# A change to a kernel

A Trainium2 kernel in raw Bass. Each change is traced through the code before it is run; then its result is given, and at the end why.

## The inputs

From the reference program:

~~~python
kernel_name = 'mk_gps_d1_gnn_r32_9f9d51'
~~~

The reference program's inputs, by name, type and shape:

~~~text
x: float32 [625, 512]
src: int32 [10000]
dst: int32 [10000]
edge_attr_8: float32 [10000, 8]
edge_attr_8_n2: float32 [10000, 8]
L0_gnn_Wqkv: float32 [512, 1536]
L0_gnn_bqkv: float32 [1536]
L0_gnn_Wo: float32 [512, 512]
L0_gnn_bo: float32 [512]
L0_gnn_ln1_g: float32 [512]
L0_gnn_ln1_b: float32 [512]
L0_gnn_W1: float32 [512, 2048]
L0_gnn_b1: float32 [2048]
L0_gnn_W2: float32 [2048, 512]
L0_gnn_b2: float32 [512]
L0_gnn_ln2_g: float32 [512]
L0_gnn_ln2_b: float32 [512]
L0_mix_ln1_g: float32 [2, 512]
L0_mix_ln1_b: float32 [2, 512]
L0_mix_ln2_g: float32 [2, 512]
L0_mix_ln2_b: float32 [2, 512]
L0_mix_Wq: float32 [2, 512, 512]
L0_mix_bq: float32 [2, 512]
L0_mix_Wk: float32 [2, 512, 512]
L0_mix_bk: float32 [2, 512]
L0_mix_Wv: float32 [2, 512, 512]
L0_mix_bv: float32 [2, 512]
L0_mix_Wo: float32 [2, 512, 512]
L0_mix_bo: float32 [2, 512]
L0_mix_proj: float32 [2, 256, 64]
L0_mix_W1: float32 [2, 512, 2048]
L0_mix_b1: float32 [2, 2048]
L0_mix_W2: float32 [2, 2048, 512]
L0_mix_b2: float32 [2, 512]
L0_ffn_gate_w: float32 [512, 16]
L0_ffn_gate_b: float32 [16]
L0_ffn_shared_w1: float32 [512, 768]
L0_ffn_shared_b1: float32 [768]
L0_ffn_shared_w2: float32 [384, 512]
L0_ffn_shared_b2: float32 [512]
L0_ffn_shared_act: float32 [5]
L0_ffn_expert_w1: float32 [16, 512, 768]
L0_ffn_expert_b1: float32 [16, 768]
L0_ffn_expert_w2: float32 [16, 384, 512]
L0_ffn_expert_b2: float32 [16, 512]
L0_ffn_expert_act: float32 [16, 5]
~~~

## The kernel

This version passes the check below. Parts that the changes do not touch are left out, as marked.

~~~python
from contextlib import ExitStack
import concourse.bass as bass
from concourse import mybir
ALU = mybir.AluOpType
ACT = mybir.ActivationFunctionType
F32 = mybir.dt.float32
I32 = mybir.dt.int32
U32 = mybir.dt.uint32
AX_X = mybir.AxisListType.X
RMAX = bass.bass_isa.ReduceOp.max
P, T = 125, 5
N = P * T
D, KD = 512, 4
H, DH = 8, 64
FF, FM = 2048, 16
NF = 256
NE, NI, KI = 16, 384, 3
LAYERS = 3
GNN = 2
EDGES = 10000
EB = EDGES // P
EG = 4
PAIRS = N * N
BLOCK = 128
BLOCKS = (2 * N + NE * (BLOCK - 1)) // BLOCK
CHUNKS = [(0, 3), (3, 5)]
QK_NORM = float(DH) ** -0.25
GNN_SCALE = float(D) ** -0.5
EPS_LN = 1e-5
EPS_RF = 1e-4
MASK = -1e30
WSLOTS = 6
WPER = 12
class Ring:
    def __init__(self, banks, filled, drained):
        self.banks, self.filled, self.drained, self.at = banks, filled, drained, {}
    def add(self, job):
        assert job not in self.at, job
        self.at[job] = len(self.at)
        return self.at[job]
    def bank(self, job):
        return self.banks[self.at[job] % len(self.banks)]
    def count(self, job):
        return self.at[job] + 1
def columns(c):
    t0, t1 = CHUNKS[c]
    return t0 * P, t1 * P
def gps_layer(nc, A, out):
    ctx = ExitStack()
    with ctx:
        def sb(name, shape, dt=F32):
            return ctx.enter_context(nc.sbuf_tensor(name, shape, dt))
        def sem(name):
            return ctx.enter_context(nc.semaphore(name))
        pair_table = nc.dram_tensor("pair_table", (PAIRS + 128, H), F32, kind="Internal").ap()
        slot_in = nc.dram_tensor("slot_in", (BLOCKS * BLOCK, D), F32, kind="Internal").ap()
        slot_out = nc.dram_tensor("slot_out", (BLOCKS * BLOCK, D), F32, kind="Internal").ap()
        act_table = nc.dram_tensor("act_table", (NE + 1, 8), F32, kind="Internal").ap()
        XN = sb("XN", [P, T, D])
        MX = sb("MX", [P, T, D])
        ZB = sb("ZB", [128, T * D])
        Z = ZB[0:P, :].rearrange("p (t d) -> p t d", t=T)
        YT = sb("YT", [128, KD, N])
        QK = sb("QK", [128, 2, KD, N])
        V1 = sb("V1", [P, T, H, DH + 1])
        ARENA = sb("ARENA", [128, 10240])
        W = sb("W", [128, WSLOTS, KD * 512])
        ROWB = sb("ROWB", [P, 2, 3, D])
        EXPB = sb("EXPB", [128, 2560])
        TRB = sb("TRB", [128, 2 * 1250])
        PROJ = sb("PROJ", [128, 2, NF])
        KMA = sb("KMA", [P, H])
        spare_i = sb("spare_i", [P, 1], I32)
        spare = sb("spare", [P, 1])
        CTX = sb("CTX", [128, 2, 2, DH + 1])
# ... lines 76 to 79 left out
        COLS = sb("COLS", [128, 120])
# ... lines 81 to 85 left out
        DG = sb("DG", [P, T, 2, H])
        KM = sb("KM", [P, H])
        KMH = sb("KMH", [H, 1])
        KDIAG = sb("KDIAG", [H, H])
        ones = sb("ones", [H, 128])
        NK = sb("NK", [P, T, H])
        QM = sb("QM", [P, H, T])
        NQ = sb("NQ", [P, H, T])
        REC = sb("REC", [P, 2, T])
        src_i = sb("src_i", [P, EB], I32)
        dst_i = sb("dst_i", [P, EB], I32)
        key = sb("key", [P, EB])
        srcf = sb("srcf", [P, EB])
        EA = sb("EA", [P, EB, H])
        EA2 = sb("EA2", [P, EB, H])
        VC = EA2
        before = sb("before", [P, EB])
        idx = sb("idx", [P, EB], U32)
        emax = sb("emax", [P, H])
# ... lines 105 to 110 left out
        PROJR = EXPB[:, 0:512].rearrange("p (l a c d) -> p l a c d", l=2, a=2, c=2)
        VROWS = EXPB[:, 512:640]
        KP = ARENA[0:P, :].rearrange("p (h t m) -> p h t m", h=H, t=T)
        HT = ARENA[:, 0:FM * N].rearrange("p (f n) -> p f n", f=FM)
        SQQ = ZB[:, 0:KD * N].rearrange("p (k n) -> p k n", k=KD)
        SQK = ARENA[:, 0:KD * N].rearrange("p (k n) -> p k n", k=KD)
        QP = [EXPB[0:P, s * 1280:(s + 1) * 1280].rearrange("p (t m) -> p t m", t=T) for s in range(2)]
        QPT = [TRB[:, s * 1250:(s + 1) * 1250] for s in range(2)]
        O = Z
        XAGAIN = QK[0:P].rearrange("p a k n -> p (a k n)")[:, 0:T * D].rearrange("p (t d) -> p t d", t=T)
        QT, KT = QK[:, 0], QK[:, 1]
        PAIRW = [ARENA[0:P, s * 5000:(s + 1) * 5000].rearrange("p (s h) -> p s h", h=H) for s in range(2)]
        TS = [EXPB[0:P, s * 625:(s + 1) * 625] for s in range(4)]
        PT = [TRB[0:P, s * 625:(s + 1) * 625].rearrange("p (s d) -> p s d", s=T) for s in range(2)]
        NEG = [TRB[0:P, 1250 + s * 625:1250 + (s + 1) * 625] for s in range(2)]
        SAME = [EXPB[0:P, s * 500:(s + 1) * 500].rearrange("p (j q) -> p j q", j=EG) for s in range(2)]
        SAMEL = [EXPB[0:P, 1000 + s * 500:1500 + s * 500].rearrange("p (j q) -> p j q", j=EG) for s in range(2)]
        banks = [ctx.enter_context(nc.psum_tensor(f"bank{i}", [128, 512], F32)) for i in range(8)]
        act_filled, act_drained = sem("act_filled"), sem("act_drained")
        vec_filled, vec_drained = sem("vec_filled"), sem("vec_drained")
        RA = Ring(banks[0:4], act_filled, act_drained)
        RV = Ring(banks[4:8], vec_filled, vec_drained)
        vec_step, act_step, pool_step = sem("vec_step"), sem("act_step"), sem("pool_step")
        x_loaded, rows_loaded, rowb_loaded, rowb_again = sem("x_loaded"), sem("rows_loaded"), sem("rowb_loaded"), sem("rowb_again")
        edges_loaded, attrs_loaded = sem("edges_loaded"), sem("attrs_loaded")
# ... lines 136 to 144 left out
        edge_attr_ready, edge_max_part, edge_max_all = sem("edge_attr_ready"), sem("edge_max_part"), sem("edge_max_all")
# ... lines 146 to 150 left out
        WFREE = W[:, :, :].rearrange("p s n -> p (s n)")
        SW1 = WFREE[:, 0:KD * 2 * NI].rearrange("p (k n) -> p k n", k=KD)
        GATEW = WFREE[:, 3072:3136].rearrange("p (k e) -> p k e", k=KD)
        SB1 = WFREE[0:P, 3136:3904]
        QKFREE = QK[:, :, :, :].rearrange("p a k n -> p (a k n)")
        SW2 = QKFREE[:, 2560:4096].rearrange("p (k n) -> p k n", k=KI)
        SB2 = QKFREE[0:P, 4096:4608]
        GATEB = QKFREE[0:P, 4608:4624]
        SACT = QKFREE[0:P, 4624:4632]
        EW1 = [ARENA[:, s * 4608:s * 4608 + 3072].rearrange("p (k n) -> p k n", k=KD) for s in range(2)]
        EW2 = [ARENA[:, s * 4608 + 3072:(s + 1) * 4608].rearrange("p (k n) -> p k n", k=KI) for s in range(2)]
        EB2 = [ARENA[:, 9216 + s * 512:9216 + (s + 1) * 512] for s in range(2)]
        def pair_of(base, size):
            return [WFREE[:, base + s * size:base + (s + 1) * size] for s in range(2)]
        XG, XGT = pair_of(4096, 512), pair_of(5120, 512)
        HB, GC, TE, TET = pair_of(6144, 768), pair_of(7680, 384), pair_of(8448, 384), pair_of(9216, 384)
        EB1, UC = pair_of(9984, 768), pair_of(11520, 384)
        OG = [EXPB[:, s * 512:(s + 1) * 512] for s in range(2)]
        SIG = [EXPB[:, 1024 + s * 384:1408 + s * 384] for s in range(2)]
        EACT = [EXPB[:, 1792 + s * 8:1800 + s * 8] for s in range(2)]
        UPPER, ONESP = ROWB[:, 1, 0, 0:P], ROWB[:, 1, 1, 0:P]
        COUNT_I = ROWB[:, 1, 2, 0:BLOCKS].bitcast(I32)
        COUNT = ROWB[:, 1, 2, 32:32 + BLOCKS]
        THRESH = ROWB[:, 1, 2, 64:69]
        UPTO = ROWB[:, 1, 2, 128:384].rearrange("p (a b) -> p a b", a=NE)
        TR = TRB[0:P, :]
        LOGIT = TR[:, 0:80].rearrange("p (t e) -> p t e", t=T)
        LMAX, LSUM = TR[:, 80:85], TR[:, 85:90]
        TOP = TR[:, 96:136].rearrange("p (t e) -> p t e", t=T)
        TOPI = TR[:, 136:176].bitcast(U32).rearrange("p (t e) -> p t e", t=T)
        TOPF = TR[:, 176:186].rearrange("p (t c) -> p t c", t=T)
        CW = TR[:, 186:196].rearrange("p (t c) -> p t c", t=T)
        PICK = TR[:, 256:416].rearrange("p (t c e) -> p t c e", t=T, c=2)
        PICKED = TR[:, 416:496].rearrange("p (t e) -> p t e", t=T)
        RANK = TR[:, 512:608].rearrange("p (t e) -> p t e", t=T + 1)
        NBLK, UPBLK, BASE = TR[:, 608:624], TR[:, 624:640], TR[:, 640:656]
        CMP = TR[:, 1024:1024 + 400]
        SLOTF = TR[:, 656:666]
        SLOT = TR[:, 672:682].bitcast(U32)
        BLKF = TR[:, 704:729]
        BLKE = TR[:, 736:761].bitcast(I32)
        GOT = ARENA[0:P, 0:T * 2 * D].rearrange("p (t c d) -> p t c d", t=T, c=2)
        PRM = sb("PRM", [NE + 1, 8])
        PRMT = sb("PRMT", [NE + 1, 4])
        prm_in, prm_step_a, prm_step_d, prm_done, prm_stored = sem("prm_in"), sem("prm_step_a"), sem("prm_step_d"), sem("prm_done"), sem("prm_stored")
        ffn_w_loaded, ffn_b_loaded, count_ready, tiles_ready = sem("ffn_w_loaded"), sem("ffn_b_loaded"), sem("count_ready"), sem("tiles_ready")
        logits_ready, gate_exp, picked_ready, routed, slots_filled = sem("logits_ready"), sem("gate_exp"), sem("picked_ready"), sem("routed"), sem("slots_filled")
        sgate_ready, ssig_ready, ste_ready = sem("sgate_ready"), sem("ssig_ready"), sem("ste_ready")
        w1_loaded, w2_loaded = [sem(f"w1_loaded{s}") for s in range(2)], [sem(f"w2_loaded{s}") for s in range(2)]
        prm_loaded, xg_loaded = [sem(f"prm_loaded{s}") for s in range(2)], [sem(f"xg_loaded{s}") for s in range(2)]
        stored = [sem(f"stored{s}") for s in range(2)]
        xt_filled, xgt_ready, h_filled, h_drained = sem("xt_filled"), sem("xgt_ready"), sem("h_filled"), sem("h_drained")
        g_ready, u_ready, gu_ready, sig_ready, te_ready, tt_filled, tet_ready = sem("g_ready"), sem("u_ready"), sem("gu_ready"), sem("sig_ready"), sem("te_ready"), sem("tt_filled"), sem("tet_ready")
        o_filled, o_drained, gathered, y_ready, y_stored = sem("o_filled"), sem("o_drained"), sem("gathered"), sem("y_ready"), sem("y_stored")
        XT_BANK, H_BANK, TT_BANK, O_BANK = [banks[0], banks[1]], [banks[2:4], banks[4:6]], banks[6], banks[7]
        def run_blocks(engine, step):
            for b in range(3):
                step(b, b // 2, b % 2)
            with engine.Fori(1, (BLOCKS - 3) // 2) as i:
                step(2 * i + 1, i, 1)
                step(2 * i + 2, i + 1, 0)
            for b in range(2 * ((BLOCKS - 3) // 2) + 1, BLOCKS + 1):
                step(b, b // 2, b % 2)
# ... lines 214 to 222 left out
        def col(name, L, k):
            c = col_at[name, L] + k
            return COLS[:, c:c + 1]
        def weight(chunk):
            return W[:, chunk % WSLOTS, :].rearrange("p (k n) -> p k n", k=KD)
        def pair_columns(L, t):
            return t * P, (t + 1) * P
        block = ctx.enter_context(nc.Block())
        @block.tensor
        def _(pe):
            seen = {}
            def wait(s, n):
                if seen.get(s.name, 0) < n:
                    pe.wait_ge(s, n)
                    seen[s.name] = n
            def bank_for(ring, job):
                n = ring.add(job)
                if n >= 4:
                    wait(ring.drained, n - 3)
                return ring.bank(job)
            def ready(ring, job):
                wait(ring.drained, ring.count(job))
            def chunk_loaded(c):
                wait(w_loaded[c % WSLOTS], 16 * (c // WSLOTS + 1))
            def transposes(tag, L, src):
                for c, (t0, t1) in enumerate(CHUNKS):
                    for k in range(KD):
                        ring = RV if k % 2 == 0 else RA
                        b = bank_for(ring, (tag, L, c, k))
                        for t in range(t0, t1):
                            ins = pe.transpose(b[:, (t - t0) * P:(t - t0 + 1) * P],
                                               src[:, t, k * 128:(k + 1) * 128], ident[0:P, 0:P])
                        ins.then_inc(ring.filled, 1)
            def column_form_ready(tag, L):
                ready(RV, (tag, L, 1, 2))
                ready(RA, (tag, L, 1, 3))
            def rows_product(ring, job, chunk, t):
                b = bank_for(ring, job)
                for k in range(KD):
                    ins = pe.matmul(b[0:P, :], YT[:, k, t * P:(t + 1) * P], weight(chunk)[:, k, :],
                                    start=(k == 0), stop=(k == KD - 1))
                ins.then_inc(ring.filled, 1)
# ... lines 265 to 273 left out
            def edge_group(g):
                b = bank_for(RV, ("keys", g))
                wait(edge_exp_ready, 1)
                for j in range(EG):
                    ins = pe.transpose(b[0:P, j * P:(j + 1) * P], key[:, g * EG + j:g * EG + j + 1].to_broadcast([P, P]),
                                       ident[0:P, 0:P])
                ins.then_inc(vec_filled, 1)
            def edge_sums(g):
                b = bank_for(RV, ("sums", g))
                ready(RV, ("keys", g))
                for j in range(EG):
                    ins = pe.matmul(b[0:P, j * H:(j + 1) * H], SAME[g % 2][:, j, :], EA[:, g * EG + j, :],
                                    start=True, stop=True)
                ins.then_inc(vec_filled, 1)
# ... lines 288 to 321 left out
                    def features(tag, x, h, tp):
                        b = bank_for(RA, (tag, L, h, tp))
                        r0 = 64 * (h % 2)
                        for t in range(2 * tp, min(2 * tp + 2, T)):
                            ins = pe.matmul(b[0:P, (t - 2 * tp) * NF:(t - 2 * tp + 1) * NF],
                                            x[r0:r0 + DH, h // 2, t * P:(t + 1) * P],
                                            PROJ[r0:r0 + DH, L % 2, :], start=True, stop=True)
                        ins.then_inc(act_filled, 1)
                    def q_features(h):
                        for tp in range(3):
                            features("qd", QT, h, tp)
                    def attend(h):
                        ready(RV, ("qt", L, h, 2))
                        ready(RV, ("ctx", L, h))
                        b = bank_for(RV, ("o", L, h))
                        for t in range(T):
                            for mh in range(2):
                                blk = mh * T + t
                                ins = pe.matmul(b[0:P, t * (DH + 1):(t + 1) * (DH + 1)],
                                                QPT[h % 2][:, blk * P:(blk + 1) * P], CTX[:, h % 2, mh, :],
                                                start=(mh == 0), stop=(mh == 1))
                        ins.then_inc(vec_filled, 1)
# ... lines 344 to 381 left out
                    def scores(i):
                        dt, h = divmod(i, H)
                        r0 = 64 * (h % 2)
                        for c in range(2):
                            n0, n1 = columns(c)
                            b = bank_for(RV, ("s", i, c))
                            pe.matmul(b[0:P, 0:n1 - n0], KT[r0:r0 + DH, h // 2, dt * P:(dt + 1) * P],
                                      QT[r0:r0 + DH, h // 2, n0:n1], start=True, stop=True).then_inc(vec_filled, 1)
                    def probs_turned(i):
                        wait(p_ready, i + 1)
                        for j in range(2):
                            b = bank_for(RA, ("pt", i, j))
                            for s in range(4 * j, min(4 * j + 4, T)):
                                ins = pe.transpose(b[0:P, (s - 4 * j) * P:(s - 4 * j + 1) * P],
                                                   TS[i % 4][:, s * P:(s + 1) * P], ident[0:P, 0:P])
                            ins.then_inc(act_filled, 1)
                    def gather_messages(i):
                        ready(RA, ("pt", i, 1))
                        b = bank_for(RV, ("agg", i))
                        for s in range(T):
                            ins = pe.matmul(b[0:P, 0:DH], PT[i % 2][:, s, :], V1[:, s, i % H, 0:DH],
                                            start=(s == 0), stop=(s == T - 1))
                        ins.then_inc(vec_filled, 1)
# ... lines 405 to 460 left out
            def shared_hidden(t):
                for half in range(2):
                    b = bank_for(RV, ("sh", t, half))
                    for k in range(KD):
                        ins = pe.matmul(b[0:P, 0:NI], YT[:, k, t * P:(t + 1) * P], SW1[:, k, half * NI:(half + 1) * NI],
                                        start=(k == 0), stop=(k == KD - 1))
                    ins.then_inc(vec_filled, 1)
# ... lines 468 to 491 left out
            def turn_tokens(b, j, s):
                pe.wait_ge(xg_loaded[s], 16 * (j + 1))
                if not (isinstance(b, int) and b < 2):
                    pe.wait_ge(xgt_ready, b - 1)
                for k in range(KD):
                    ins = pe.transpose(XT_BANK[s][:, k * 128:(k + 1) * 128], XG[s][:, k * 128:(k + 1) * 128], ident[:, :])
                ins.then_inc(xt_filled, 1)
            def hidden(b, j, s):
                pe.wait_ge(w1_loaded[s], 16 * (j + 1))
                pe.wait_ge(xgt_ready, b + 1)
                if not (isinstance(b, int) and b < 2):
                    pe.wait_ge(h_drained, b - 1)
                for half in range(2):
                    for k in range(KD):
                        ins = pe.matmul(H_BANK[s][half][:, 0:NI], XGT[s][:, k * 128:(k + 1) * 128],
                                        EW1[s][:, k, half * NI:(half + 1) * NI], start=(k == 0), stop=(k == KD - 1))
                ins.then_inc(h_filled, 1)
            def output(b, j, s):
                pe.wait_ge(te_ready, b + 1)
                if not (isinstance(b, int) and b < 1):
                    pe.wait_ge(tet_ready, b)
                for k in range(KI):
                    ins = pe.transpose(TT_BANK[:, k * 128:(k + 1) * 128], TE[s][:, k * 128:(k + 1) * 128], ident[:, :])
                ins.then_inc(tt_filled, 1)
                pe.wait_ge(tet_ready, b + 1)
                pe.wait_ge(w2_loaded[s], 32 * (j + 1))
                if not (isinstance(b, int) and b < 1):
                    pe.wait_ge(o_drained, b)
                for k in range(KI):
                    ins = pe.matmul(O_BANK[:, :], TET[s][:, k * 128:(k + 1) * 128], EW2[s][:, k, :], start=(k == 0), stop=(k == KI - 1))
                ins.then_inc(o_filled, 1)
            def step(b, j, s):
                last = isinstance(b, int) and b >= BLOCKS
                if isinstance(b, int) and b == 0:
                    turn_tokens(0, 0, 0)
                if not last:
                    hidden(b, j, s)
                    if not (isinstance(b, int) and b == BLOCKS - 1):
                        turn_tokens(b + 1, j + s, 1 - s)
                if not (isinstance(b, int) and b == 0):
                    output(b - 1, j - 1 + s, 1 - s)
            run_blocks(pe, step)
        @block.sync
        def _(sp):
# ... lines 536 to 571 left out
            for c in range(WPER * LAYERS):
# ... lines 573 to 577 left out
                if c == WPER * GNN + 8:
                    sp.wait_ge(vec_filled, RV.count(("s", T * H - 1, 1)))
                    sp.dma_start(XAGAIN, x_rows).then_inc(x_again, 16)
            ring, job = chunk_last[WPER * GNN + 7]
            sp.wait_ge(ring.filled, ring.count(job))
            sp.dma_start(SW1, A["L0_ffn_shared_w1"].rearrange("(k p) n -> p k n", p=128)).then_inc(ffn_w_loaded, 16)
            sp.dma_start(GATEW, A["L0_ffn_gate_w"].rearrange("(k p) n -> p k n", p=128)).then_inc(ffn_w_loaded, 16)
            sp.dma_start(SW2, A["L0_ffn_shared_w2"].rearrange("(k p) n -> p k n", p=128)).then_inc(ffn_w_loaded, 16)
            sp.dma_start(SB1, A["L0_ffn_shared_b1"].partition_broadcast(P)).then_inc(ffn_b_loaded, 16)
            sp.dma_start(SB2, A["L0_ffn_shared_b2"].partition_broadcast(P)).then_inc(ffn_b_loaded, 16)
            sp.dma_start(GATEB, A["L0_ffn_gate_b"].partition_broadcast(P)).then_inc(ffn_b_loaded, 16)
            sp.wait_ge(prm_stored, 16)
            sp.dma_start(SACT, act_table[NE].partition_broadcast(P)).then_inc(ffn_b_loaded, 16)
            def step(b, j, s):
                if isinstance(b, int) and b >= BLOCKS:
                    return
                first = isinstance(b, int) and b < 2
                e = sp.value_load(BLKE[0:1, bass.ds(b, 1)], min_val=0, max_val=NE - 1)
                if not first:
                    sp.wait_ge(h_filled, b - 1)
                sp.dma_start(EW1[s], A["L0_ffn_expert_w1"][bass.ds(e, 1)].rearrange("o (k p) n -> p (o k) n", p=128)).then_inc(w1_loaded[s], 16)
                if not first:
                    sp.wait_ge(xt_filled, b - 1)
                sp.dma_start(XG[s], slot_in[bass.ds(b * BLOCK, BLOCK), :]).then_inc(xg_loaded[s], 16)
                if not first:
                    sp.wait_ge(te_ready, b - 1)
                sp.dma_start(EB1[s], A["L0_ffn_expert_b1"][bass.ds(e, 1)].rearrange("o n -> (o n)").partition_broadcast(128)).then_inc(prm_loaded[s], 16)
                sp.dma_start(EACT[s], act_table[bass.ds(e, 1)].rearrange("o n -> (o n)").partition_broadcast(128)).then_inc(prm_loaded[s], 16)
                if not first:
                    sp.wait_ge(o_drained, b - 1)
                sp.dma_start(EW2[s], A["L0_ffn_expert_w2"][bass.ds(e, 1)].rearrange("o (k p) n -> p (o k) n", p=128)).then_inc(w2_loaded[s], 16)
                sp.dma_start(EB2[s], A["L0_ffn_expert_b2"][bass.ds(e, 1)].rearrange("o n -> (o n)").partition_broadcast(128)).then_inc(w2_loaded[s], 16)
            sp.wait_ge(routed, 1)
            sp.wait_ge(slots_filled, 16 * 2 * T)
            sp.wait_ge(vec_drained, RV.count(("so", T - 1)))
            run_blocks(sp, step)
            for t in range(T):
# ... lines 615 to 618 left out
        def _(pool):
            nc.gpsimd.memset(ident[:, :], 0.0).then_inc(pool_step, 1)
            nc.gpsimd.memset(lower[:, :], 1.0).then_inc(pool_step, 1)
            nc.gpsimd.memset(ones[:, :], 1.0).then_inc(pool_step, 1)
            pool.wait_ge(pool_step, 3)
            nc.gpsimd.affine_select(out=ident[:, :], in_=ident[:, :], compare_op=ALU.not_equal, fill=1.0, base=0,
# ... lines 625 to 654 left out
            for dt in range(T):
# ... lines 656 to 659 left out
                pool.dma_start(PAIRW[dt % 2], pair_table[dt * P * N:(dt + 1) * P * N, :].rearrange("(p s) h -> p s h", p=P))\
                    .then_inc(pairw_loaded[dt % 2], 16)
            pool.wait_ge(vec_drained, RV.count(("x2", 1, T - 1)))
            nc.gpsimd.iota(COUNT_I, pattern=[[1, BLOCKS]], base=0, channel_multiplier=0).then_inc(count_ready, 1)
            nc.gpsimd.memset(UPPER, 1.0).then_inc(pool_step, 1)
            nc.gpsimd.memset(ONESP, 1.0).then_inc(pool_step, 1)
            pool.wait_ge(pool_step, 8)
            nc.gpsimd.affine_select(out=UPPER, in_=UPPER, compare_op=ALU.is_gt, fill=0.0, base=0,
                                    pattern=[[1, P]], channel_multiplier=-1).then_inc(tiles_ready, 1)
            pool.wait_ge(slots_zeroed, 16 * BLOCKS)
            pool.wait_ge(routed, 1)
            for t in range(T):
                for c in range(2):
                    pool.indirect_dma_start(out=slot_in[:, :], out_offset=bass.IndirectOffsetOnAxis(ap=SLOT[:, 2 * t + c:2 * t + c + 1], axis=0),
                                            in_=Z[:, t, :], in_offset=None).then_inc(slots_filled, 16)
            def step(b, j, s):
                if isinstance(b, int) and b == 0:
                    return
                b, j, s = b - 1, j - 1 + s, 1 - s
                pool.wait_ge(o_drained, b + 1)
                pool.dma_start(slot_out[bass.ds(b * BLOCK, BLOCK), :], OG[s]).then_inc(stored[s], 16)
            run_blocks(pool, step)
            pool.wait_ge(stored[0], 16 * ((BLOCKS + 1) // 2))
            pool.wait_ge(stored[1], 16 * (BLOCKS // 2))
            for t in range(T):
                for c in range(2):
                    pool.indirect_dma_start(out=GOT[:, t, c, :], out_offset=None, in_=slot_out[:, :],
                                            in_offset=bass.IndirectOffsetOnAxis(ap=SLOT[:, 2 * t + c:2 * t + c + 1], axis=0)).then_inc(gathered, 16)
        @block.scalar
        def _(act):
            seen = {}
            steps = [0]
            def wait(s, n):
                if seen.get(s.name, 0) < n:
                    act.wait_ge(s, n)
                    seen[s.name] = n
            drained = [0]
            def fill_of(job):
                assert RA.at[job] == drained[0], (job, drained[0])
                drained[0] += 1
                wait(act_filled, RA.count(job))
                return RA.bank(job)
            def std(n):
                wait(var_ready, n + 1)
                nc.scalar.activation(sd[:, :], mv[:, :, 1], ACT.Sqrt, bias=eps_ln[0:P, :]).then_inc(std_ready, 1)
# ... lines 705 to 742 left out
                    def q_exp(h):
                        wait(qbias_ready, H * L + h + 1)
                        if h >= 2:
                            wait(vec_filled, RV.count(("qt", L, h - 2, 2)))
                        for tp in range(3):
                            b = fill_of(("qd", L, h, tp))
                            for t in range(2 * tp, min(2 * tp + 2, T)):
                                ins = nc.scalar.activation(QP[h % 2][:, t, :], b[0:P, (t - 2 * tp) * NF:(t - 2 * tp + 1) * NF],
                                                           ACT.Exp, bias=NQ[:, h, t:t + 1])
                            ins.then_inc(act_drained, 1)
                    def k_exp(h):
                        wait(kbias_ready, L + 1)
                        for t in range(T):
                            ins = nc.scalar.activation(KP[:, h, t, :], KP[:, h, t, :], ACT.Exp, bias=NK[:, t, h:h + 1])
                        ins.then_inc(kexp_done, 1)
# ... lines 758 to 800 left out
            for t in range(T):
# ... lines 802 to 805 left out
                if t >= 2:
                    wait(vec_filled, RV.count(("so", t - 2)))
                nc.scalar.copy(TET[s].rearrange("p (k n) -> p k n", k=KI)[:, :, 0:P], b[:, 0:KI * P].rearrange("p (k n) -> p k n", k=KI))\
                    .then_inc(act_drained, 1)
            def take_tokens(b, s):
                act.wait_ge(xt_filled, b + 1)
                if not (isinstance(b, int) and b < 2):
                    act.wait_ge(h_filled, b - 1)
                nc.scalar.copy(XGT[s], XT_BANK[s][:, :]).then_inc(xgt_ready, 1)
            def step(b, j, s):
                last = isinstance(b, int) and b >= BLOCKS
                if isinstance(b, int) and b == 0:
                    take_tokens(0, 0)
                if not last and not (isinstance(b, int) and b == BLOCKS - 1):
                    take_tokens(b + 1, 1 - s)
                if not (isinstance(b, int) and b == 0):
                    act.wait_ge(tt_filled, b)
                    if not (isinstance(b, int) and b < 3):
                        act.wait_ge(o_filled, b - 2)
                    nc.scalar.copy(TET[1 - s], TT_BANK[:, 0:NI]).then_inc(tet_ready, 1)
                if not last:
                    act.wait_ge(g_ready, b + 1)
                    nc.scalar.activation(SIG[s], GC[s], ACT.Sigmoid, scale=EACT[s][:, 0:1]).then_inc(sig_ready, 1)
            act.wait_ge(vec_drained, RV.count(("so", T - 1)))
            run_blocks(act, step)
        @block.vector
        def _(dve):
# ... lines 833 to 835 left out
            V = nc.vector
            def wait(s, n):
                if seen.get(s.name, 0) < n:
                    dve.wait_ge(s, n)
                    seen[s.name] = n
            def then(ins):
                steps[0] += 1
                ins.then_inc(vec_step, 1)
                dve.wait_ge(vec_step, steps[0])
            def fill_of(job):
                assert RV.at[job] == drained[0], (job, drained[0])
                drained[0] += 1
                wait(vec_filled, RV.count(job))
                return RV.bank(job)
            def stats(src, t):
                then(V.bn_stats(st[:, t, :], src[:, t, :]))
                return V.bn_aggr(mv[:, t, :], st[:, t, :])
            def normalize(n, src, dst, ready):
                wait(std_ready, n + 1)
                then(V.reciprocal(rstd[:, :], sd[:, :]))
                for t in range(T):
                    V.tensor_scalar(dst[:, t, :], src[:, t, :], mv[:, t, 0:1], rstd[:, t:t + 1], ALU.subtract, ALU.mult)\
                        .then_inc(ready, 1)
            def norm(n, src, dst, ready):
                for t in range(T):
                    ins = stats(src, t)
                ins.then_inc(var_ready, 1)
                normalize(n, src, dst, ready)
            def from_column_form(tag, L):
                for c in range(2):
                    n0, n1 = columns(c)
                    for k in (0, 2):
                        b = fill_of((tag, L, c, k))
                        if tag in ("y1", "y2"):
                            name = "ln1" if tag == "y1" else "ln2"
                            V.tensor_scalar(YT[:, k, n0:n1], b[:, 0:n1 - n0], col(name + "_g", L, k), col(name + "_b", L, k),
                                            ALU.mult, ALU.add).then_inc(vec_drained, 1)
                        else:
                            V.tensor_copy(YT[:, k, n0:n1], b[:, 0:n1 - n0]).then_inc(vec_drained, 1)
            V.memset(eps_ln[:, :], EPS_LN).then_inc(vec_step, 1)
            V.memset(neg1[:, :], -1.0).then_inc(vec_step, 1)
            V.memset(halves[:, :], 0.0).then_inc(vec_step, 1)
            V.memset(V1[:, :, :, DH:DH + 1], 1.0).then_inc(vec_step, 1)
            steps[0] = 4
            dve.wait_ge(vec_step, 4)
            V.memset(halves[0:64, 0:1], 0.5).then_inc(vec_step, 1)
            steps[0] = 5
            then(V.memset(halves[64:128, 1:2], 0.5))
# ... lines 884 to 890 left out
            c0 = col_at["bk", 0]
            V.tensor_scalar(COLS[:, c0:c0 + 2 * KD], COLS[:, c0:c0 + 2 * KD], QK_NORM, None, ALU.mult).then_inc(kcol_ready, 1)
            wait(xn_ready, T)
            wait(consts_ready, 1)
            then(V.tensor_copy(spare[:, :], spare_i[:, :]))
            wait(edges_loaded, 32)
            V.tensor_copy(key[:, :], dst_i[:, :]).then_inc(vec_step, 1)
            steps[0] += 1
            then(V.tensor_copy(srcf[:, :], src_i[:, :]))
            then(V.scalar_tensor_tensor(out=key[:, :], in0=key[:, :], scalar=float(N), in1=srcf[:, :], op0=ALU.mult, op1=ALU.add))
            wait(attrs_loaded, 32)
            then(V.tensor_tensor(EA[:, :, :], EA[:, :, :], EA2[:, :, :], ALU.add))
            V.tensor_reduce(emax[:, :], EA[:, :, :].rearrange("p j h -> p h j"), AX_X, ALU.max).then_inc(edge_max_part, 1)
            def edge_same(g):
                b = fill_of(("keys", g))
                rows = b[0:P, 0:EG * P].rearrange("p (j q) -> p j q", j=EG)
                V.tensor_tensor(SAME[g % 2], rows, key[:, g * EG:(g + 1) * EG].unsqueeze(2).to_broadcast([P, EG, P]),
                                ALU.is_equal).then_inc(vec_drained, 1)
                wait(vec_drained, drained[0])
                then(V.tensor_tensor(SAMEL[g % 2], SAME[g % 2], lower[:, :].unsqueeze(1).to_broadcast([P, EG, P]), ALU.mult))
                V.tensor_reduce(before[:, g * EG:(g + 1) * EG], SAMEL[g % 2], AX_X, ALU.add).then_inc(vec_step, 1)
                steps[0] += 1
            def edge_take(g):
                b = fill_of(("sums", g))
                V.tensor_copy(VC[:, g * EG:(g + 1) * EG, :], b[0:P, 0:EG * H].rearrange("p (j h) -> p j h", j=EG))\
                    .then_inc(vec_drained, 1)
            for L in range(LAYERS):
# ... lines 918 to 928 left out
                resid = V.tensor_tensor(dst[:, :, :], src[:, :, :], ROWB[:, L % 2, 1, :].unsqueeze(1).to_broadcast([P, T, D]), ALU.add)
                resid.then_inc(vec_step, 1)
                steps[0] += 1
                resid_step = steps[0]
                from_column_form("y1", L)
                for m in range(KD):
                    for c in range(2):
                        n0, n1 = columns(c)
                        b = fill_of(("q", L, m, c))
                        V.tensor_scalar(QT[:, m, n0:n1], b[:, 0:n1 - n0], col("bq", L, m), QK_NORM if L != GNN else GNN_SCALE,
                                        ALU.add, ALU.mult).then_inc(vec_drained, 1)
                for t in range(T):
                    b = fill_of(("v", L, t))
                    V.tensor_tensor(V1[:, t, :, 0:DH], b[0:P, :].rearrange("p (h d) -> p h d", h=H),
                                    ROWB[:, L % 2, 0, :].rearrange("p (h d) -> p h d", h=H), ALU.add).then_inc(vec_drained, 1)
                if L != GNN:
                    b = fill_of(("diag", L))
                    V.tensor_copy(DG[:, :, :, :], b[0:P, 0:T * 2 * H].rearrange("p (t q h) -> p t q h", t=T, q=2)).then_inc(vec_drained, 1)
                    for h in range(H):
                        wait(act_drained, RA.count(("kd", L, h, 2)))
                        V.tensor_reduce(KM[:, h:h + 1], KP[:, h, :, :], mybir.AxisListType.XY, ALU.max).then_inc(kmax_part, 1)
                    def q_max(h):
                        for tp in range(3):
                            job = ("qd", L, h, tp)
                            wait(act_filled, RA.count(job))
                            n = min(2, T - 2 * tp)
                            V.tensor_reduce(QM[:, h, 2 * tp:2 * tp + n],
                                            RA.bank(job)[0:P, 0:n * NF].rearrange("p (t m) -> p t m", m=NF), AX_X, ALU.max)\
                                .then_inc(vec_step, 1)
                            steps[0] += 1
                        dve.wait_ge(vec_step, steps[0])
                        V.scalar_tensor_tensor(out=NQ[:, h, :], in0=QM[:, h, :], scalar=-1.0, in1=DG[:, :, 0, h],
                                               op0=ALU.mult, op1=ALU.subtract).then_inc(qbias_ready, 1)
                    wait(vec_drained, drained[0])
                    q_max(0)
# ... lines 964 to 974 left out
                    def take_o(h):
                        b = fill_of(("o", L, h))
                        o = b[0:P, 0:T * (DH + 1)].rearrange("p (t e) -> p t e", t=T)
                        then(V.reciprocal(REC[:, h % 2, :], o[:, :, DH]))
                        V.tensor_tensor(O[:, :, h * DH:(h + 1) * DH], o[:, :, 0:DH],
                                        REC[:, h % 2, :].unsqueeze(2).to_broadcast([P, T, DH]), ALU.mult).then_inc(vec_drained, 1)
# ... lines 981 to 1111 left out
            def shared_te(t):
                s = t % 2
                wait(ssig_ready, t + 1)
                if t >= 2:
                    wait(act_filled, RA.count(("st", t - 2)))
                V.scalar_tensor_tensor(out=TE[s][0:P], in0=UC[s][0:P], scalar=SACT[:, 1:2], in1=SIG[s][0:P], op0=ALU.mult, op1=ALU.mult)\
                    .then_inc(ste_ready, 1)
# ... lines 1119 to 1161 left out
            then(V.tensor_reduce(BLKF, cb, AX_X, ALU.add))
            V.tensor_scalar(BLKE, BLKF, float(NE - 1), None, ALU.min).then_inc(routed, 1)
            then(V.tensor_tensor(MX[:, :, :], XN[:, :, :], SB2.unsqueeze(1).to_broadcast([P, T, D]), ALU.add))
            shared_te(0)
# ... lines 1166 to 1171 left out
            def step(b, j, s):
                last = isinstance(b, int) and b >= BLOCKS
                if not last:
                    dve.wait_ge(h_filled, b + 1)
                    dve.wait_ge(prm_loaded[s], 32 * (j + 1))
                    V.tensor_tensor(HB[s][:, 0:NI], H_BANK[s][0][:, 0:NI], EB1[s][:, 0:NI], ALU.add)
                    V.tensor_tensor(HB[s][:, NI:2 * NI], H_BANK[s][1][:, 0:NI], EB1[s][:, NI:2 * NI], ALU.add).then_inc(h_drained, 1)
                    dve.wait_ge(h_drained, b + 1)
                    gu = HB[s].rearrange("p (n c) -> p n c", c=2)
                    V.tensor_scalar(GC[s], gu[:, :, 0], EACT[s][:, 3:4], EACT[s][:, 5:6], ALU.min, ALU.max).then_inc(g_ready, 1)
                    V.tensor_scalar(UC[s], gu[:, :, 1], EACT[s][:, 4:5], EACT[s][:, 6:7], ALU.min, ALU.max).then_inc(u_ready, 1)
                    dve.wait_ge(g_ready, b + 1)
                    dve.wait_ge(u_ready, b + 1)
                    V.scalar_tensor_tensor(out=UC[s], in0=UC[s], scalar=EACT[s][:, 2:3], in1=GC[s], op0=ALU.add, op1=ALU.mult).then_inc(gu_ready, 1)
                if not (isinstance(b, int) and b == 0):
                    q = 1 - s
                    dve.wait_ge(o_filled, b)
                    dve.wait_ge(w2_loaded[q], 32 * (j + s))
                    if not (isinstance(b, int) and b < 3):
                        dve.wait_ge(stored[q], 16 * (j + s - 1))
                    V.tensor_tensor(OG[q], O_BANK[:, :], EB2[q], ALU.add).then_inc(o_drained, 1)
                if not last:
                    dve.wait_ge(sig_ready, b + 1)
                    dve.wait_ge(gu_ready, b + 1)
                    if not (isinstance(b, int) and b < 2):
                        dve.wait_ge(tt_filled, b - 1)
                    V.scalar_tensor_tensor(out=TE[s], in0=UC[s], scalar=EACT[s][:, 1:2], in1=SIG[s], op0=ALU.mult, op1=ALU.mult).then_inc(te_ready, 1)
            run_blocks(dve, step)
            dve.wait_ge(gathered, 16 * 2 * T)
            for t in range(T):
                then(V.scalar_tensor_tensor(out=MX[:, t, :], in0=GOT[:, t, 0, :], scalar=CW[:, t, 0:1], in1=MX[:, t, :], op0=ALU.mult, op1=ALU.add))
                V.scalar_tensor_tensor(out=MX[:, t, :], in0=GOT[:, t, 1, :], scalar=CW[:, t, 1:2], in1=MX[:, t, :], op0=ALU.mult, op1=ALU.add)\
                    .then_inc(y_ready, 1)
_OUTS = [((625, 512), "float32")]
def kernel(**inputs):
# ... lines 1207 to 1212 left out
    for name in inputs:
        a = _np.ascontiguousarray(inputs[name])
        arrays[f"in_{name}_dram"] = a
        aps[name] = nc.dram_tensor(f"in_{name}_dram", a.shape, _mybir.dt.from_np(a.dtype), kind="ExternalInput").ap()
    outs = [nc.dram_tensor(f"out_{i}_dram", shape, _mybir.dt.from_np(_np.dtype(dtype)), kind="ExternalOutput").ap()
# ... lines 1218 to 1223 left out
~~~

## The check

Each version is built for the chip and then run in the instruction-level simulator with its race detector on. The run must end, and the outputs must be finite and agree with the reference within bounds. A version can fail by a data race, a semaphore race, a deadlock, NaN or inf, wrong values, a read of memory that it has not written, or a refusal by the build. The simulator fills memory that was never written with NaN and refuses most reads of bytes that still belong to an earlier tile.

## Change 1, to the kernel above

~~~diff
--- before.py
+++ after.py
@@ -159,15 +159,16 @@
         SACT = QKFREE[0:P, 4624:4632]
         EW1 = [ARENA[:, s * 4608:s * 4608 + 3072].rearrange("p (k n) -> p k n", k=KD) for s in range(2)]
         EW2 = [ARENA[:, s * 4608 + 3072:(s + 1) * 4608].rearrange("p (k n) -> p k n", k=KI) for s in range(2)]
-        EB2 = [ARENA[:, 9216 + s * 512:9216 + (s + 1) * 512] for s in range(2)]
         def pair_of(base, size):
             return [WFREE[:, base + s * size:base + (s + 1) * size] for s in range(2)]
         XG, XGT = pair_of(4096, 512), pair_of(5120, 512)
         HB, GC, TE, TET = pair_of(6144, 768), pair_of(7680, 384), pair_of(8448, 384), pair_of(9216, 384)
-        EB1, UC = pair_of(9984, 768), pair_of(11520, 384)
+        UC = pair_of(11520, 384)
+        ROW1 = [QKFREE[0:1, s * 1288:(s + 1) * 1288] for s in range(2)]
+        ROWS = [WFREE[:, 9984:9984 + 1288], QKFREE[:, 2576:2576 + 1288]]
+        EB1, EB2, EACT = [r[:, 0:768] for r in ROWS], [r[:, 768:1280] for r in ROWS], [r[:, 1280:1288] for r in ROWS]
         OG = [EXPB[:, s * 512:(s + 1) * 512] for s in range(2)]
         SIG = [EXPB[:, 1024 + s * 384:1408 + s * 384] for s in range(2)]
-        EACT = [EXPB[:, 1792 + s * 8:1800 + s * 8] for s in range(2)]
         UPPER, ONESP = ROWB[:, 1, 0, 0:P], ROWB[:, 1, 1, 0:P]
         COUNT_I = ROWB[:, 1, 2, 0:BLOCKS].bitcast(I32)
         COUNT = ROWB[:, 1, 2, 32:32 + BLOCKS]
@@ -197,8 +198,9 @@
         logits_ready, gate_exp, picked_ready, routed, slots_filled = sem("logits_ready"), sem("gate_exp"), sem("picked_ready"), sem("routed"), sem("slots_filled")
         sgate_ready, ssig_ready, ste_ready = sem("sgate_ready"), sem("ssig_ready"), sem("ste_ready")
         w1_loaded, w2_loaded = [sem(f"w1_loaded{s}") for s in range(2)], [sem(f"w2_loaded{s}") for s in range(2)]
-        prm_loaded, xg_loaded = [sem(f"prm_loaded{s}") for s in range(2)], [sem(f"xg_loaded{s}") for s in range(2)]
+        row_loaded, xg_loaded = [sem(f"row_loaded{s}") for s in range(2)], [sem(f"xg_loaded{s}") for s in range(2)]
         stored = [sem(f"stored{s}") for s in range(2)]
+        rows_spread = sem("rows_spread")
         xt_filled, xgt_ready, h_filled, h_drained = sem("xt_filled"), sem("xgt_ready"), sem("h_filled"), sem("h_drained")
         g_ready, u_ready, gu_ready, sig_ready, te_ready, tt_filled, tet_ready = sem("g_ready"), sem("u_ready"), sem("gu_ready"), sem("sig_ready"), sem("te_ready"), sem("tt_filled"), sem("tet_ready")
         o_filled, o_drained, gathered, y_ready, y_stored = sem("o_filled"), sem("o_drained"), sem("gathered"), sem("y_ready"), sem("y_stored")
@@ -514,7 +516,7 @@
                     ins = pe.transpose(TT_BANK[:, k * 128:(k + 1) * 128], TE[s][:, k * 128:(k + 1) * 128], ident[:, :])
                 ins.then_inc(tt_filled, 1)
                 pe.wait_ge(tet_ready, b + 1)
-                pe.wait_ge(w2_loaded[s], 32 * (j + 1))
+                pe.wait_ge(w2_loaded[s], 16 * (j + 1))
                 if not (isinstance(b, int) and b < 1):
                     pe.wait_ge(o_drained, b)
                 for k in range(KI):
@@ -594,19 +596,16 @@
                 first = isinstance(b, int) and b < 2
                 e = sp.value_load(BLKE[0:1, bass.ds(b, 1)], min_val=0, max_val=NE - 1)
                 if not first:
+                    sp.wait_ge(xt_filled, b - 1)
+                sp.dma_start(XG[s], slot_in[bass.ds(b * BLOCK, BLOCK), :]).then_inc(xg_loaded[s], 16)
+                if not first:
                     sp.wait_ge(h_filled, b - 1)
                 sp.dma_start(EW1[s], A["L0_ffn_expert_w1"][bass.ds(e, 1)].rearrange("o (k p) n -> p (o k) n", p=128)).then_inc(w1_loaded[s], 16)
                 if not first:
-                    sp.wait_ge(xt_filled, b - 1)
-                sp.dma_start(XG[s], slot_in[bass.ds(b * BLOCK, BLOCK), :]).then_inc(xg_loaded[s], 16)
-                if not first:
-                    sp.wait_ge(te_ready, b - 1)
-                sp.dma_start(EB1[s], A["L0_ffn_expert_b1"][bass.ds(e, 1)].rearrange("o n -> (o n)").partition_broadcast(128)).then_inc(prm_loaded[s], 16)
-                sp.dma_start(EACT[s], act_table[bass.ds(e, 1)].rearrange("o n -> (o n)").partition_broadcast(128)).then_inc(prm_loaded[s], 16)
-                if not first:
-                    sp.wait_ge(o_drained, b - 1)
-                sp.dma_start(EW2[s], A["L0_ffn_expert_w2"][bass.ds(e, 1)].rearrange("o (k p) n -> p (o k) n", p=128)).then_inc(w2_loaded[s], 16)
-                sp.dma_start(EB2[s], A["L0_ffn_expert_b2"][bass.ds(e, 1)].rearrange("o n -> (o n)").partition_broadcast(128)).then_inc(w2_loaded[s], 16)
+                    sp.wait_ge(rows_spread, b - 1)
+                sp.dma_start(ROW1[s][:, 0:2 * NI], A["L0_ffn_expert_b1"][bass.ds(e, 1)]).then_inc(row_loaded[s], 16)
+                sp.dma_start(ROW1[s][:, 2 * NI:2 * NI + D], A["L0_ffn_expert_b2"][bass.ds(e, 1)]).then_inc(row_loaded[s], 16)
+                sp.dma_start(ROW1[s][:, 2 * NI + D:], act_table[bass.ds(e, 1)]).then_inc(row_loaded[s], 16)
             sp.wait_ge(routed, 1)
             sp.wait_ge(slots_filled, 16 * 2 * T)
             sp.wait_ge(vec_drained, RV.count(("so", T - 1)))
@@ -673,12 +672,17 @@
                     pool.indirect_dma_start(out=slot_in[:, :], out_offset=bass.IndirectOffsetOnAxis(ap=SLOT[:, 2 * t + c:2 * t + c + 1], axis=0),
                                             in_=Z[:, t, :], in_offset=None).then_inc(slots_filled, 16)
             def step(b, j, s):
-                if isinstance(b, int) and b == 0:
-                    return
-                b, j, s = b - 1, j - 1 + s, 1 - s
-                pool.wait_ge(o_drained, b + 1)
-                pool.dma_start(slot_out[bass.ds(b * BLOCK, BLOCK), :], OG[s]).then_inc(stored[s], 16)
+                if not (isinstance(b, int) and b >= BLOCKS):
+                    pool.wait_ge(row_loaded[s], 48 * (j + 1))
+                    if not (isinstance(b, int) and b < 2):
+                        pool.wait_ge(o_drained, b - 1)
+                    nc.gpsimd.partition_broadcast(ROWS[s], ROW1[s], 128).then_inc(rows_spread, 1)
+                if not (isinstance(b, int) and b < 2):
+                    pool.dma_start(slot_out[bass.ds((b - 2) * BLOCK, BLOCK), :], OG[s]).then_inc(stored[s], 16)
+            pool.wait_ge(vec_drained, RV.count(("so", T - 1)))
             run_blocks(pool, step)
+            pool.wait_ge(o_drained, BLOCKS)
+            pool.dma_start(slot_out[(BLOCKS - 1) * BLOCK:BLOCKS * BLOCK, :], OG[(BLOCKS - 1) % 2]).then_inc(stored[(BLOCKS - 1) % 2], 16)
             pool.wait_ge(stored[0], 16 * ((BLOCKS + 1) // 2))
             pool.wait_ge(stored[1], 16 * (BLOCKS // 2))
             for t in range(T):
@@ -814,6 +818,12 @@
                 nc.scalar.copy(XGT[s], XT_BANK[s][:, :]).then_inc(xgt_ready, 1)
             def step(b, j, s):
                 last = isinstance(b, int) and b >= BLOCKS
+                if not last:
+                    e = act.value_load(BLKE[0:1, bass.ds(b, 1)], min_val=0, max_val=NE - 1)
+                    if not (isinstance(b, int) and b < 2):
+                        act.wait_ge(o_filled, b - 1)
+                    act.dma_start(EW2[s], A["L0_ffn_expert_w2"][bass.ds(e, 1)].rearrange("o (k p) n -> p (o k) n", p=128))\
+                        .then_inc(w2_loaded[s], 16)
                 if isinstance(b, int) and b == 0:
                     take_tokens(0, 0)
                 if not last and not (isinstance(b, int) and b == BLOCKS - 1):
@@ -826,6 +836,7 @@
                 if not last:
                     act.wait_ge(g_ready, b + 1)
                     nc.scalar.activation(SIG[s], GC[s], ACT.Sigmoid, scale=EACT[s][:, 0:1]).then_inc(sig_ready, 1)
+            act.wait_ge(routed, 1)
             act.wait_ge(vec_drained, RV.count(("so", T - 1)))
             run_blocks(act, step)
         @block.vector
@@ -893,14 +904,6 @@
             wait(xn_ready, T)
             wait(consts_ready, 1)
             then(V.tensor_copy(spare[:, :], spare_i[:, :]))
-            wait(edges_loaded, 32)
-            V.tensor_copy(key[:, :], dst_i[:, :]).then_inc(vec_step, 1)
-            steps[0] += 1
-            then(V.tensor_copy(srcf[:, :], src_i[:, :]))
-            then(V.scalar_tensor_tensor(out=key[:, :], in0=key[:, :], scalar=float(N), in1=srcf[:, :], op0=ALU.mult, op1=ALU.add))
-            wait(attrs_loaded, 32)
-            then(V.tensor_tensor(EA[:, :, :], EA[:, :, :], EA2[:, :, :], ALU.add))
-            V.tensor_reduce(emax[:, :], EA[:, :, :].rearrange("p j h -> p h j"), AX_X, ALU.max).then_inc(edge_max_part, 1)
             def edge_same(g):
                 b = fill_of(("keys", g))
                 rows = b[0:P, 0:EG * P].rearrange("p (j q) -> p j q", j=EG)
@@ -941,6 +944,15 @@
                     b = fill_of(("v", L, t))
                     V.tensor_tensor(V1[:, t, :, 0:DH], b[0:P, :].rearrange("p (h d) -> p h d", h=H),
                                     ROWB[:, L % 2, 0, :].rearrange("p (h d) -> p h d", h=H), ALU.add).then_inc(vec_drained, 1)
+                if L == 0:
+                    wait(edges_loaded, 32)
+                    V.tensor_copy(key[:, :], dst_i[:, :]).then_inc(vec_step, 1)
+                    steps[0] += 1
+                    then(V.tensor_copy(srcf[:, :], src_i[:, :]))
+                    then(V.scalar_tensor_tensor(out=key[:, :], in0=key[:, :], scalar=float(N), in1=srcf[:, :], op0=ALU.mult, op1=ALU.add))
+                    wait(attrs_loaded, 32)
+                    then(V.tensor_tensor(EA[:, :, :], EA[:, :, :], EA2[:, :, :], ALU.add))
+                    V.tensor_reduce(emax[:, :], EA[:, :, :].rearrange("p j h -> p h j"), AX_X, ALU.max).then_inc(edge_max_part, 1)
                 if L != GNN:
                     b = fill_of(("diag", L))
                     V.tensor_copy(DG[:, :, :, :], b[0:P, 0:T * 2 * H].rearrange("p (t q h) -> p t q h", t=T, q=2)).then_inc(vec_drained, 1)
@@ -1173,7 +1185,7 @@
                 last = isinstance(b, int) and b >= BLOCKS
                 if not last:
                     dve.wait_ge(h_filled, b + 1)
-                    dve.wait_ge(prm_loaded[s], 32 * (j + 1))
+                    dve.wait_ge(rows_spread, b + 1)
                     V.tensor_tensor(HB[s][:, 0:NI], H_BANK[s][0][:, 0:NI], EB1[s][:, 0:NI], ALU.add)
                     V.tensor_tensor(HB[s][:, NI:2 * NI], H_BANK[s][1][:, 0:NI], EB1[s][:, NI:2 * NI], ALU.add).then_inc(h_drained, 1)
                     dve.wait_ge(h_drained, b + 1)
@@ -1186,7 +1198,6 @@
                 if not (isinstance(b, int) and b == 0):
                     q = 1 - s
                     dve.wait_ge(o_filled, b)
-                    dve.wait_ge(w2_loaded[q], 32 * (j + s))
                     if not (isinstance(b, int) and b < 3):
                         dve.wait_ge(stored[q], 16 * (j + s - 1))
                     V.tensor_tensor(OG[q], O_BANK[:, :], EB2[q], ALU.add).then_inc(o_drained, 1)
~~~

### Trace

1. Hunks in order.
   - Aliases: `EB2` leaves ARENA, `EACT` leaves EXPB and `EB1` is narrowed. New names are `ROW1` (QKFREE partition 0, columns 0:2576) and `ROWS` (WFREE 9984:11272 and QKFREE 2576:3864). `EB1`/`EB2`/`EACT` become slices of `ROWS`.
   - Semaphores: `prm_loaded` becomes `row_loaded`, and `rows_spread` is new.
   - Tensor engine: the `w2_loaded` wait goes from 32 to 16 per use.
   - Sync step: XG goes first, then EW1, then three one-partition row loads. EW2 leaves.
   - Pool step: wait rows, wait `o_drained`, broadcast, then store block b-2. The last block's store follows the loop.
   - Scalar step: reads BLKE and issues EW2; a `routed` wait is added before the loop.
   - Vector: edge preparation moves into L == 0. The HB wait becomes `rows_spread`, and the `w2_loaded` wait before OG goes.

2. Loop bounds. N = 625, so `BLOCKS` = (1250 + 16*127)//128 = 3282//128 = 25, which fits `BLKF = TR[:, 704:729]`. `run_blocks` gives b = 0, 1, 2. With (25-3)//2 = 11, the Fori takes i = 1..10, b = 3..22. The tail `range(23, 26)` gives 23, 24, 25. The trip b = 25 exists on every engine and drains the pipeline.

3. Do the new slices collide? `ROW1[0]` is 0:1288, `ROW1[1]` 1288:2576, `ROWS[1]` 2576:3864, all disjoint. Each row is 768 + 512 + 8 = 1288 wide, which matches the slices. They cover SW2 (2560:4096) but not SB2 (4096:4608) or SACT (4624:4632). SW2's readers are the "so" products; sync and pool both wait `vec_drained` for ("so", T-1) before writing. XAGAIN's readers are partly left out, so no finding is taken from them. `ROWS[0]` ends at 11272, below UC at 11520.

4. Row loading. Sync, b = 2: `sp.wait_ge(rows_spread, b - 1)` = 1, so block 0's broadcast has read `ROW1[0]`. Pool, b = 2, j = 1: `row_loaded[0]` >= 96, three loads of 16 twice. A third set of increments waits for `rows_spread` 3, so no early increment can fill the count. This respects the Trainium skill's DMA page: only the full count means that the data landed. For b = 24, j = 12: 48*13 = 624, again thirteen triples.

5. Broadcast overwrite. Pool, b = 3, slot 1, waits `o_drained` >= 2, so OG of block 1 has read `EB2[1]`. Could `EB1[1]`/`EACT[1]` of block 1 still be in use? OG(1) waited `o_filled` 2, which needs `te_ready` 2, the TE operation of block 1. That in turn waited `sig_ready` and `gu_ready`, so every reader is ordered. GpSimd touches only SBUF here.

6. EW2 on the scalar queue. Its BLKE read follows `act.wait_ge(routed, 1)`, and `routed` is raised by the instruction that writes BLKE. At b = 2, `o_filled` >= 1 means output(0) is done with `EW2[0]`. The tensor engine waits `w2_loaded[0]` >= 16*(j+1), one load per use, and a later load cannot begin before that output. The removed DVE wait guarded `EB2`, which DVE now knows through `rows_spread` from its preceding step.

7. Is there a cycle? Scalar step b waits `o_filled` b-1, raised in tensor step b-1 by output(b-2). That needs `tet_ready` b-1 (scalar step b-1), `te_ready` b-1 (DVE step b-2), EW2 of b-2 (scalar step b-2) and `o_drained` b-2 (DVE step b-2). The tokens turned before it, for b, need only sync step b's first load. DVE step b waits pool step b, which waits OG(b-2) in DVE step b-1. These edges close no cycle; no deadlock.

8. Moved edge preparation. key and EA are now produced after the L = 0 V products. The group users sit under GNN, and `edge_max_part` follows once. The pool side that waits on it is left out. The edge reads keep `edges_loaded` and `attrs_loaded`, and each dependent read follows a `then`. No fault shows in the printed lines.

9. Stores of OG. In the old step every store was preceded by `pool.wait_ge(o_drained, b + 1)` for its own block. The new step stores block b-2, needing `o_drained` >= b-1, and the only such wait is nested under `if not (isinstance(b, int) and b >= BLOCKS):`.
   - b = 2: waits `o_drained` 1, stores block 0. Ordered.
   - b = 12: waits 11, stores block 10. Ordered.
   - b = 24: waits 23, stores block 22 from `OG[0]`. Ordered.
   - b = 25: the guard is false, so there is no wait. The second `if` is true, so `slot_out` block 23 is stored from `OG[1]`, needing `o_drained` 24.

10. Does anything else order that store? Pool's last value seen is 23. After the broadcast for b = 24 it issues the block 22 store and then the block 23 store. `pool.wait_ge(o_drained, BLOCKS)` comes after it.
    DVE writes `OG[1]` for block 23 in step 24. That step opens with `dve.wait_ge(rows_spread, b + 1)` = 25, raised by that very broadcast. Before OG it then runs the adds, the clamps and the UC operation. So the DVE write begins only after the broadcast, just where pool becomes free to issue the DMA, and no semaphore joins them. The DMA may read the old block 21 contents.
    DVE's own wait at b = 24 is `stored[1]` >= 16*(12+0-1) = 176, met by the eleven stores of blocks 1..21. It does not cover the twelfth, block 23.

11. Side effect. The twelfth store's increments of `stored[1]` may arrive around DVE's wait for 176. The eleventh store was issued one pool step earlier, so mixing is possible though less direct. If the stale row survived, block 23's routed tokens would also get wrong values wherever that block is used.

12. Ranking. The unordered read of `OG[1]` by the b = 25 store against the DVE write is present on every schedule. The semaphore mix and the wrong values are its consequences. The other rearrangements close on their waits. The forecast is a data race on `OG[1]` in the drain trip.

Verdict before the run: it fails with a data race (chance of passing: 4 in 100).

### Result

The version failed with a semaphore race.

~~~text
SemaphoreRace: DVE (I-7663) waits for semaphore $176 stored1 >= 176, which can be met by Pool (I-4434) (incremented it to 176) and also by Pool (I-4439) (incremented it to 192): on hardware the wait may pass after either.
~~~

## Trying a fix

Steps 9 to 11 found it. I-7663 is DVE's `stored[1]` wait for 176 at b = 24; I-4434 is the block 21 store, I-4439 the unguarded block 23 store, reaching 192. Trip 25 must wait `o_drained` 24, so that wait must leave the broadcast guard.

~~~diff
--- before.py
+++ after.py
@@ -673,8 +673,8 @@
                                             in_=Z[:, t, :], in_offset=None).then_inc(slots_filled, 16)
             def step(b, j, s):
+                if not (isinstance(b, int) and b < 2):
+                    pool.wait_ge(o_drained, b - 1)
                 if not (isinstance(b, int) and b >= BLOCKS):
                     pool.wait_ge(row_loaded[s], 48 * (j + 1))
-                    if not (isinstance(b, int) and b < 2):
-                        pool.wait_ge(o_drained, b - 1)
                     nc.gpsimd.partition_broadcast(ROWS[s], ROW1[s], 128).then_inc(rows_spread, 1)
                 if not (isinstance(b, int) and b < 2):
~~~

At b = 25 Pool waits `o_drained` 24. DVE raises that after its wait for `stored[1]` 176 and its write of `OG[1]`, so the store's increment to 192 and its read both follow. The broadcast for b = 24 precedes this wait, so no cycle arises; earlier trips only swap two waits that both must hold. The remaining risk is a fault in left-out lines, likely around reused QK space or the moved edge preparation, hidden until now. Chance of passing: 88 in 100.

The patched version passed the check.

The run confirms that moving the wait out of the broadcast guard cures the fault; it was not run on a chip. Only trip 25 gains order, and that order is needed. Every other trip with both waits merely takes them in the other order, so no part of the change is given up. The feared fault in left-out lines did not show in this check.

## Why change 1 failed

The race checker's rule decides: an increment that a `>=` wait does not count, but that could also meet it, must be ordered after that wait or after the counted increments. Before the change, every store waited on its own block's `o_drained`. In trip 25 the new step makes no such wait, so the increment to 192 is ordered after neither.

A chip can be harmed (not run): the store can read `OG[1]` before DVE writes it, and the Trainium skill's DMA page says increments of two DMAs in flight on one semaphore can fill each other's count.

The trace in hindsight. Steps 9 and 10 found the missing wait and the right numbers. The error is in steps 11 and 12. Step 11 called the mixing of `stored[1]` "possible though less direct", and step 12 made it a consequence of the data race. Both follow separately from the missing wait. In DVE's program `dve.wait_ge(stored[q], ...)` stands just before the `OG[q]` write, so the unordered increment concerns the wait, which DVE reaches first. Step 10 asked whether the wait covers the twelfth store, but not whether that store's increment can meet the wait.

Step 11 also says the eleventh store was issued "one pool step earlier". Block 21 is stored at b = 23, two pool steps before b = 25. Step 7's "need only sync step b's first load" is too narrow: `turn_tokens` also waits `xgt_ready`, and the load sits behind earlier waits on sync. Step 1 says that `EB1` is narrowed, but it stays 768 columns wide and only its second slot moves. Step 3 says that the new slices cover SW2, but they overlap only 2560:3864 of it. Step 10 says that DVE's step opens with the `rows_spread` wait, but `dve.wait_ge(h_filled, b + 1)` comes first. Step 8 says that the group users sit under GNN, but the lines that call them are left out, so the printed code does not support it. None of these errors hid the fault.

To carry over. When a pipelined step moves a store to a later trip, evaluate each guard in the drain trip and check that the store is still ordered after its producer, by its own wait or through other waits. If the producer first waits on the store's semaphore, the missing edge can surface as a semaphore race at that wait, ahead of the data race.
